# A change to a kernel

A Trainium2 kernel in raw Bass. Each change is traced through the code before it is run; then its result is given, and at the end why.

## The inputs

The reference program's inputs, by name, type and shape:

~~~text
x: float32 [8, 256, 128]
ctx_512: float32 [8, 64, 64]
L0_xattn_Wq: float32 [128, 128]
L0_xattn_bq: float32 [128]
L0_xattn_Wk: float32 [64, 128]
L0_xattn_bk: float32 [128]
L0_xattn_Wv: float32 [64, 128]
L0_xattn_bv: float32 [128]
L0_xattn_Wo: float32 [128, 128]
L0_xattn_bo: float32 [128]
L0_ffn_Wg: float32 [8, 128, 512]
L0_ffn_Wu: float32 [8, 128, 512]
L0_ffn_Wd: float32 [8, 512, 128]
~~~

## The kernel

This version passes the check below. Parts that the changes do not touch are left out, as marked.

~~~python
from contextlib import ExitStack
import concourse.bass as bass
from concourse import mybir
from concourse.alu_op_type import AluOpType as ALU
F32 = mybir.dt.float32
BF16 = mybir.dt.bfloat16
F16 = mybir.dt.float16
I32 = mybir.dt.int32
F32R = mybir.dt.float32r
ACT = mybir.ActivationFunctionType
AX = mybir.AxisListType
P = 128
# ... lines 13 to 18 left out
def build(nc, x, ctx_in, Wq, bq, Wk, bk, Wv, bv, Wo, bo, Wg, Wu, Wd, out):
    B, LQ, D = x.shape
    _, LK, DC = ctx_in.shape
    E, _, F = Wg.shape
    H = 16
    DH = D // H
    SCALE = float(DH) ** -0.5
    T = LQ // P
    NT = B * T
    R = 4
    J = H // R
    PAIRS = H // 2
    CB = 512 // LQ
    NC = B // CB
    CH = CB * LQ
    FT = F // P
    UN = E * FT
    KT_TILES = B * LK // P
    assert D == P and 2 * LK == P and FT == 4 and CH == 512 and NT == 16 and CB == 2 and UN == 32
    with ExitStack() as es:
        def sb(name, shape, dt=F32):
            return es.enter_context(nc.sbuf_tensor(name, shape, dt))
# ... lines 41 to 45 left out
        wv_sb = sb("wv_sb", [DC + 1, D])
# ... lines 47 to 61 left out
        steps = sb("steps", [P, 8])
# ... lines 63 to 74 left out
        xn = sb("xn", [P, 4, D])
        xn2 = sb("xn2", [P, T, D])
# ... lines 77 to 79 left out
        xh = sb("xh", [P, 2, CH], F16)
        xl = sb("xl", [P, 2, CH], F16)
        q_hi = sb("q_hi", [P, CB, LQ], F16)
        q_lo = sb("q_lo", [P, CB, LQ], F16)
        k_rows = sb("k_rows", [P, CB, R, LK], F32R)
        k_rows16 = sb("k_rows16", [P, B - CB, R, LK], F16)
        q_op16 = sb("q_op16", [P, CB, R, LQ], F16)
# ... lines 87 to 94 stand in the diff
        k_op = sb("k_op", [P, CB, R, J * LK], F32R)
# ... lines 96 to 103 stand in the diff
        wnormd = sb("wnormd", [3, 4])
        wexp = sb("wexp", [P, 3])
# ... lines 106 to 110 left out
        h32 = sb("h32", [P, 4, CH])
        hh = [sb(f"hh{u}", [P, CH], F16) for u in range(4)]
# ... lines 113 to 131 stand in the diff
        K0_BANK, V0_BANK, V1_BANK, XT0_BANK, MT0_BANK = 0, 1, 2, 7, 3
# ... lines 133 to 145 stand in the diff
        LAST = 21
        SILU = ((0, OFF[0][0] + 9), (OFF[0][1] + 13, UN + OFF[1][0] + 9), (2 * UN + OFF[2][1] + 13, NC * UN + FT))
        NS = NC * UN + FT
        def half(i):
            if i < NC * UN - FT:
                return slice(0, CH)
            return slice(0, LQ) if i < NC * UN else slice(LQ, CH)
# ... lines 153 to 167 left out
        def n_exp(b, r):
            return R * b + r + 1
# ... lines 170 to 176 left out
        s_ident, s_cst, s_krow, s_vz, s_vone, s_np, s_mask = (sem("identity_set"), sem("constants_set"), sem("key_rows_set"), sem("values_cleared"),
# ... lines 178 to 180 left out
        s_kh0, s_kl0, s_vsb = sem("first_k_hi_ready"), sem("first_k_lo_ready"), sem("values_copied")
        s_ms1, s_sh1 = sem("ln1_minus_mean"), sem("ln1_shift")
        s_kh, s_kl, s_kop, s_kc = sem("k_hi_ready"), sem("k_lo_ready"), [sem(f"k_operand_ready{i}") for i in range(2)], sem("chunk_keys_copied")
        s_v1, s_vr, s_v2, s_v3 = sem("v_part1"), sem("v_residue"), sem("v_part2"), sem("v_part3")
        s_st, s_mv, s_ve, s_rstd, s_xn = sem("ln1_stats"), sem("ln1_mean_var"), sem("ln1_var_eps"), sem("ln1_rstd"), sem("ln1_rows")
        s_xnT_ps, s_xnT, s_xbo = sem("xnT_in_psum"), sem("xnT_copied"), sem("x_plus_bo")
# ... lines 187 to 189 left out
        s_s_ps, s_nm, s_nmh, s_nml = sem("scores_in_psum"), sem("max_ready"), sem("max_hi"), sem("max_parts")
        s_nmT_ps, s_nmT = sem("maxT_in_psum"), sem("maxT_copied")
        s_st_ps, s_p, s_ph, s_pl = sem("shifted_in_psum"), sem("prob_ready"), sem("prob_hi"), sem("prob_lo")
        s_o_ps, s_rs, s_o = sem("out_in_psum"), sem("sums_inverted"), sem("out_normed")
        s_wo_ps, s_x1 = sem("wo_in_psum"), sem("x1_ready")
        s_ones_all, s_sums0, s_sq, s_sq_ps, s_bd, s_steps, s_ksc, s_scaled = (sem("ones_square_set"), sem("sums_cleared"), sem("squares_summed"), sem("square_sums_in_psum"),
# ... lines 196 to 274 left out
        def _(pool):
# ... lines 276 to 289 left out
            def add_bo(c):
# ... lines 291 to 293 left out
                pool.tensor_tensor(xbo[:, 4 * c:4 * c + 4, :], x_sb[:, 4 * c:4 * c + 4, :],
                                   bo_sb[:, :].unsqueeze(1).to_broadcast([P, 4, D]), ALU.add).then_inc(s_xbo, 1)
            def norm_rows(c, t):
# ... lines 297 to 300 left out
                pool.tensor_scalar(xn[:, t, :], x_sb[:, n, :], mv[:, n, 0:1], rstd[:, n:n + 1], ALU.subtract, ALU.mult).then_inc(s_xn, 1)
            def key_operand(b, h):
                src = k_rows[:, b, 2 * h:2 * h + 2, :].bitcast(F32) if b < CB else k_rows16[:, b - CB, 2 * h:2 * h + 2, :]
                pool.tensor_tensor(operands(b)[1][:, b % CB, 2 * h:2 * h + 2, :].rearrange("p r (j k) -> p r j k", j=J),
                                   src.unsqueeze(2).to_broadcast([P, 2, J, LK]),
                                   k_mask[:, :].unsqueeze(1).unsqueeze(3).to_broadcast([P, 2, J, LK]), ALU.mult).then_inc(s_kop[b % CB], 1)
            def max_low(b):
# ... lines 308 to 317 stand in the diff
                pool.tensor_scalar(vare2[:, n, 0:T], mv2[:, n, :, 1], EPS, None, ALU.add).then_inc(s_ve2, 1)
                pool.tensor_scalar(minus2[:, n, 0:T], mv2[:, n, :, 0], -1.0, None, ALU.mult).then_inc(s_ve2, 1)
                pool.wait_ge(s_ve2, 2 * b + 2)
                pool.tensor_tensor(rstd2[:, n, 0:T], vare2[:, n, 0:T], half_c[:, 0:T], ALU.pow).then_inc(s_rstd2, 1)
                pool.wait_ge(s_rstd2, b + 1)
                pool.tensor_tensor(shift2[:, n, 0:T], minus2[:, n, 0:T], rstd2[:, n, 0:T], ALU.mult).then_inc(s_sh2, 1)
            def second_shift():
                pool.tensor_scalar(minus1[:, :], mv[:, 4:8, 0], -1.0, None, ALU.mult).then_inc(s_ms1, 1)
# ... lines 326 to 406 stand in the diff
                pool.tensor_tensor(hl[i % 4][:, cols], h32[:, i % 4, cols], hh[i % 4][:, cols], ALU.subtract).then_inc(s_hl, 1)
            for c in range(NC):
# ... lines 409 to 418 stand in the diff
                        add_bo(1)
                    if c + 2 < NC:
# ... lines 421 to 430 left out
        def _(act):
            act.wait_ge(s_cst, 2)
            nc.scalar.activation(silu_c[:, :], half_c[:, :], ACT.Exp).then_inc(s_table, 1)
            act.wait_ge(s_ctxT_ps, 1)
            for m in range(2):
                nc.scalar.copy(ctxT[0:DC, :, m, :], ps[0:DC, 7, :].rearrange("p (b k) -> p b k", k=LK)).then_inc(s_ctxT, 1)
            act.wait_ge(s_wq, 16)
            nc.scalar.copy(w_op, wq_sb[:, :].rearrange("p (r a d) -> p r a d", r=R, a=1).to_broadcast([P, R, 3, 32])).then_inc(s_wop, 1)
            def squares(n, src, rows, scratch):
                nc.scalar.activation(scratch, src, ACT.Square, accum_out=sums[0:rows, n:n + 1]).then_inc(s_sq, 1)
# ... lines 441 to 443 left out
            squares(3, wq_sb[:, :], P, gated[1][:, KT_TILES * DC:KT_TILES * DC + D])
            def first_rows_T(b):
                act.wait_ge(s_xnT_ps, b + 1)
# ... lines 447 to 460 stand in the diff
                    act.wait_ge(s_xnT_ps, 2)
                nc.scalar.activation(xn[:, t, :], x_sb[:, 4 + t, :], ACT.Identity, scale=rstd[:, 4 + t:5 + t], bias=shift1[:, t:t + 1]).then_inc(s_xn, 1)
            def rows_T(c):
                act.wait_ge(s_xnT_ps, c + 2)
                nc.scalar.copy(xnT[:, :], ps[:, XT_BANK[c], :]).then_inc(s_xnT, 1)
            def first_query_high(b, r):
                act.wait_ge(s_q_ps, R * b + r + 1)
                nc.scalar.activation(q_op[0:96, b, r, :], ps[0:96, Q0_BANK[b][r], 0:LQ], ACT.Identity, bias=bq_op[0:96, r:r + 1]).then_inc(s_qh, 1)
            def query_high(c):
# ... lines 470 to 472 left out
                nc.scalar.activation(q_hi[:, :, :], ps[:, QC_BANK[c], :].rearrange("p (b q) -> p b q", q=LQ), ACT.Identity,
                                     bias=bq_s[:, 0:1]).then_inc(s_qch, 1)
            def shift_rows(b, r, bank):
                act.wait_ge(s_nmT_ps, b + 1)
                c0 = LQ * b if b < CB else 0
                if b < CB:
                    nc.scalar.copy(q_op[96:P, b % CB, r, :], ps[32 * r:32 * r + 32, bank, c0:c0 + LQ]).then_inc(s_nmT, 1)
                else:
                    nc.scalar.activation(q_op16[96:P, b % CB, r, :], ps[32 * r:32 * r + 32, bank, c0:c0 + LQ], ACT.Copy, scale=1.0 / A_TOP).then_inc(s_nmT, 1)
            def max_high(b):
                act.wait_ge(s_nm, n_max(b, R - 1))
                act.wait_ge(s_nmT_ps, b)
# ... lines 485 to 501 stand in the diff
                    act.wait_ge(s_x2_ps, b)
                for t in range(T):
                    nc.scalar.activation(xn2[:, t, :], x1[:, b * T + t, :], ACT.Identity, scale=rstd2[:, b % CB, t:t + 1],
                                         bias=shift2[:, b % CB, t:t + 1]).then_inc(s_xn2, 1)
            def rows_high(b):
                act.wait_ge(s_x2_ps, b + 1)
                c, n = b // CB, b % CB
                nc.scalar.activation(xh[:, c % 2, LQ * n:LQ * n + LQ], ps[:, X2_BANK[b], 0:LQ], ACT.Copy, scale=X_SCALE).then_inc(s_xh, 1)
            def weight_high(m, e):
                nc.scalar.activation(w16[:, m, e, :], w32[:, m, e, :], ACT.Copy, scale=wscale[:, m:m + 1]).then_inc(s_wh, 1)
            act.wait_ge(s_kT_ps, 1)
            nc.scalar.activation(k_rows[0:96, 0:CB, :, :], ps[0:96, K0_BANK, :].rearrange("p (b r k) -> p b r k", r=R, b=CB),
                                 ACT.Copy, scale=SCALE).then_inc(s_kh0, 1)
# ... lines 515 to 518 left out
            squares(1, wk_sb[:, :], DC + 1, gated[0][0:DC + 1, 0:D])
            act.wait_ge(s_wv, 32)
            squares(2, wv_sb[:, :], DC + 1, gated[0][0:DC + 1, D:2 * D])
# ... lines 522 to 527 left out
                first_query_high(1, r)
            for r in range(R):
# ... lines 530 to 545 stand in the diff
            act.wait_ge(s_table, 1)
            nc.scalar.activation(silu_c[:, :], half_c[:, :], ACT.Silu).then_inc(s_table, 1)
# ... lines 548 to 555 left out
            def gate(i, u):
                cols = half(i)
# ... lines 558 to 563 left out
                if with_silu(i):
                    nc.scalar.activation(sg[i % 2][:, cols], ps[:, u % 2, cols], ACT.Silu, scale=fac[:, 7:8]).then_inc(s_sg, 1)
                else:
                    nc.scalar.activation(sg[i % 2][:, :], ps[:, u % 2, :], ACT.Tanh, scale=fac[:, 0:1]).then_inc(s_sg, 1)
            def high(i):
# ... lines 569 to 571 left out
                cols = half(i)
                nc.scalar.copy(hh[i % 4][:, cols], h32[:, i % 4, cols]).then_inc(s_hh, 1)
            def y_out(c):
# ... lines 575 to 577 left out
                nc.scalar.activation(yT[:, :], ps[:, Y_BANK, :], ACT.Copy, scale=fac[:, 2:3]).then_inc(s_yT, 1)
            def last_y_out(n):
                first, last, bank = n_down(NC * UN - FT + FT * n)
                cols = half(first)
                act.wait_ge(s_d, last + 1)
                act.wait_ge(s_y_ps, NC)
                nc.scalar.activation(yT[:, cols], ps[:, bank, cols], ACT.Copy, scale=fac[:, 2:3]).then_inc(s_yT, 1)
            def attention(b, s):
                if s == 4:
                    max_high(b)
                if 7 <= s < 9:
                    shift_rows(b, 2 * (s - 7), S_BANK[b % 2])
# ... lines 590 to 596 stand in the diff
                    rows_high(b)
            for c in range(NC):
                for k in range(UN):
# ... lines 600 to 603 left out
                    if c + 2 < NC:
                        if k == OFF[c][1] + 13:
                            rows_T(c + 2)
# ... lines 607 to 623 left out
        def _(dve):
# ... lines 625 to 650 left out
            def key_parts(r):
                keys = ps[:, KR_BANK[r], 0:(B - CB) * LK].rearrange("p (b k) -> p b k", k=LK)
                dve.wait_ge(s_kT_ps, r + 2)
                dve.wait_ge(s_ksc, 1)
                nc.vector.tensor_scalar(k_rows16[0:96, :, r, :], keys[0:96], steps[0:96, 0:1], None, ALU.mult).then_inc(s_kh, 1)
                dve.wait_ge(s_kh, r + 1)
                nc.vector.scalar_tensor_tensor(out=k_rows16[64:96, :, r, :], in0=keys[64:96], scalar=steps[64:96, 0:1],
                                               in1=k_rows16[64:96, :, r, :], op0=ALU.mult, op1=ALU.subtract).then_inc(s_kl, 1)
            def first_key_operand(j):
                nc.vector.tensor_scalar(k_op[:, 0, :, LK * j:LK * j + LK], k_rows[:, 0, :, :].bitcast(F32), k_mask[:, j:j + 1], None,
                                        ALU.mult).then_inc(s_kop[0], 1)
            def first_query_low(b, r):
                dve.wait_ge(s_qh, R * b + r + 1)
                nc.vector.scalar_tensor_tensor(out=q_op[32:64, b, r, :], in0=ps[32:64, Q0_BANK[b][r], 0:LQ], scalar=bq_op[32:64, r:r + 1],
                                               in1=q_op[32:64, b, r, :].bitcast(F32), op0=ALU.add, op1=ALU.subtract).then_inc(s_ql, 1)
            def query_low(c):
                dve.wait_ge(s_qch, c)
                nc.vector.scalar_tensor_tensor(out=q_lo[:, :, :], in0=ps[:, QC_BANK[c], :].rearrange("p (b q) -> p b q", q=LQ),
                                               scalar=bq_s[:, 0:1], in1=q_hi[:, :, :], op0=ALU.add, op1=ALU.subtract).then_inc(s_qcl, 1)
            def row_max(b, r0, r1, bank):
                dve.wait_ge(s_s_ps, R * b + r1)
                n = r1 - r0
                nc.vector.tensor_reduce(nmax[:, :, r0:r1, :].rearrange("p t r j -> p r t j"),
                                        ps[:, bank:bank + n, :].rearrange("p r (t j k) -> p r t j k", t=T, j=J),
                                        AX.X, ALU.max, negate=True).then_inc(s_nm, 1)
            def max_parts(b):
                lo = nmax_parts[:, :, :, J:2 * J]
                dve.wait_ge(s_nm, n_max(b, R - 1))
# ... lines 679 to 683 left out
                nc.vector.tensor_tensor(lo, nmax[:, :, :, :], nmax_parts[:, :, :, 0:J], ALU.subtract).then_inc(s_nml, 1)
            def norm_out(b):
# ... lines 686 to 692 stand in the diff
                                                   op0=ALU.mult, op1=ALU.mult).then_inc(s_o, 1)
            def residual(b):
# ... lines 695 to 697 left out
                nc.vector.tensor_tensor(x1[:, b * T:b * T + T, :], ps[:, O_BANK[b], 0:LQ].rearrange("p (t d) -> p t d", t=T),
# ... lines 699 to 707 left out
            def rows_low(b):
                c, n = b // CB, b % CB
                dve.wait_ge(s_xh, b + 1)
                nc.vector.scalar_tensor_tensor(out=xl[:, c % 2, LQ * n:LQ * n + LQ], in0=ps[:, X2_BANK[b], 0:LQ], scalar=X_SCALE,
                                               in1=xh[:, c % 2, LQ * n:LQ * n + LQ], op0=ALU.mult, op1=ALU.subtract).then_inc(s_xl, 1)
            def weight_low(m, e):
                dve.wait_ge(s_wh, 3 * e + m + 1)
                nc.vector.scalar_tensor_tensor(out=w16[:, 3 + m, e, :], in0=w32[:, m, e, :], scalar=wscale[:, m:m + 1], in1=w16[:, m, e, :],
                                               op0=ALU.mult, op1=ALU.subtract).then_inc(s_wl, 1)
            def bounds_squared():
                dve.wait_ge(s_sq_ps, 1)
                nc.vector.tensor_scalar(bound2[:, :], ps[:, SH0_BANK[0][0], 0:4], 1e-24, 1e24, ALU.max, ALU.min).then_inc(s_bd, 1)
            def bounds():
                dve.wait_ge(s_bd, 1)
                nc.vector.tensor_scalar(bound[:, :].bitcast(I32), bound2[:, :].bitcast(I32), 24, 23, ALU.logical_shift_right, ALU.logical_shift_left).then_inc(s_bd, 1)
                dve.wait_ge(s_bd, 2)
                nc.vector.tensor_scalar(bound[:, :], bound[:, :], 2.0 ** 65, None, ALU.mult).then_inc(s_bd, 1)
                dve.wait_ge(s_bd, 3)
                nc.vector.reciprocal(inv_bound[:, :], bound[:, :]).then_inc(s_bd, 1)
                dve.wait_ge(s_bd, 4)
                nc.vector.tensor_scalar(steps[:, 0:1], inv_bound[:, 1:2], inv_bound[:, 0:1], A_TOP * SCALE, ALU.mult, ALU.mult).then_inc(s_ksc, 1)
            def scales():
                nc.vector.tensor_scalar(steps[:, 2:3], inv_bound[:, 3:4], A_TOP / 16.0, None, ALU.mult).then_inc(s_steps, 1)
                nc.vector.tensor_scalar(steps[:, 3:4], bound[:, 3:4], 16.0 / A_TOP ** 2, None, ALU.mult).then_inc(s_steps, 1)
                nc.vector.tensor_scalar(steps[:, 1:2], inv_bound[:, 2:3], inv_bound[:, 0:1], A_TOP, ALU.mult, ALU.mult).then_inc(s_steps, 1)
                nc.vector.tensor_scalar(steps[:, 5:6], bound[:, 2:3], bound[:, 0:1], 1.0 / A_TOP, ALU.mult, ALU.mult).then_inc(s_steps, 1)
                dve.wait_ge(s_steps, 4)
                nc.vector.tensor_scalar(steps[:, 4:5], bound[:, 0:1], bound[:, 1:2], steps[:, 3:4], ALU.mult, ALU.mult).then_inc(s_scaled, 1)
                nc.vector.tensor_scalar(wq_s[:, :], wq_sb[:, :], steps[:, 2:3], None, ALU.mult).then_inc(s_scaled, 1)
                nc.vector.tensor_scalar(bq_s[:, :], bq_sb[:, :], steps[:, 2:3], None, ALU.mult).then_inc(s_scaled, 1)
                nc.vector.tensor_scalar(wv_s[:, :], wv_sb[:, :], steps[0:DC + 1, 1:2], None, ALU.mult).then_inc(s_scaled, 1)
# ... lines 739 to 755 left out
            row_max(0, 2, 4, S0_BANK[0][2])
            max_parts(0)
# ... lines 758 to 773 stand in the diff
                nc.vector.tensor_tensor(gated[0][:, 0:3 * P].rearrange("p (m f) -> p m f", m=3), ps[:, GRAM_BANK, 0:3 * P].rearrange("p (m f) -> p m f", m=3),
                                        ident[:, :].unsqueeze(1).to_broadcast([P, 3, P]), ALU.mult).then_inc(s_gd, 1)
                dve.wait_ge(s_gd, 1)
                nc.vector.tensor_reduce(wnorm[:, :], gated[0][:, 0:3 * P].rearrange("p (m f) -> p m f", m=3), AX.X, ALU.add).then_inc(s_wn, 1)
# ... lines 778 to 799 left out
            def second_rows2():
                dve.wait_ge(s_rstd2, 2)
                dve.wait_ge(s_x2_ps, 1)
                for t in range(T):
# ... lines 804 to 812 stand in the diff
            factors()
            second_rows2()
# ... lines 815 to 819 left out
            def hidden(i, u):
                cols = half(i)
# ... lines 822 to 889 left out
        def _(pe):
            pe.wait_ge(s_ident, 1)
            def warm(count, bank):
                for _ in range(count):
                    nc.tensor.transpose(ps[:, bank, 0:P], ident[:, :], ident[:, :])
            warm(12, 5)
            pe.wait_ge(s_ctx, 16)
            for n in range(KT_TILES):
                mm = nc.tensor.transpose(ps[0:DC, 7, P * n:P * n + P], ctx_sb[:, n, :], ident[:, :])
            mm.then_inc(s_ctxT_ps, 1)
            warm(7, 5)
            def keys(r):
# ... lines 902 to 909 stand in the diff
                for t in range(T):
                    mm = nc.tensor.transpose(ps[:, XT0_BANK, LQ * b + P * t:LQ * b + P * t + P], xn[:, T * b + t, :], ident[:, :])
                mm.then_inc(s_xnT_ps, 1)
            def rows_T(c):
                pe.wait_ge(s_xn, 4 * c + 4)
                for t in range(4):
                    mm = nc.tensor.transpose(ps[:, XT_BANK[c], P * t:P * t + P], xn[:, t, :], ident[:, :])
                mm.then_inc(s_xnT_ps, 1)
            def first_queries(b, r):
                nc.tensor.matmul(ps[0:96, Q0_BANK[b][r], 0:LQ], w_op[:, r, :, :].rearrange("p a d -> p (a d)"), xnT[:, LQ * b:LQ * b + LQ],
                                 start=True, stop=True).then_inc(s_q_ps, 1)
            def queries(c):
                pe.wait_ge(s_xnT, c + 2)
                if c == 1:
                    pe.wait_ge(s_scaled, 4)
                nc.tensor.matmul(ps[:, QC_BANK[c], :], wq_s[:, :], xnT[:, :], start=True, stop=True).then_inc(s_qc_ps, 1)
            def scores(b, r, bank):
                i, (q, k) = b % 2, operands(b)
                for t in range(T):
                    mm = nc.tensor.matmul(ps[:, bank, J * LK * t:J * LK * t + J * LK], q[0:96, i, r, P * t:P * t + P], k[0:96, i, r, :],
                                          start=True, stop=True)
                mm.then_inc(s_s_ps, 1)
            def maxima_T(b, bank):
                pe.wait_ge(s_nml, b + 1)
                c0 = LQ * b if b < CB else 0
                for t in range(T):
                    mm = nc.tensor.transpose(ps[:, bank, c0 + P * t:c0 + P * t + P], nmax_parts[:, t, :, :].rearrange("p r c -> p (r c)"), ident[:, :])
                mm.then_inc(s_nmT_ps, 1)
            def shifted(b, r, bank):
                i, (q, k) = b % 2, operands(b)
                for a in range(2):
# ... lines 941 to 962 stand in the diff
                pe.wait_ge(s_o, b + 1)
                for t in range(T):
                    mm = nc.tensor.matmul(ps[:, O_BANK[b], D * t:D * t + D], oT[:, P * t:P * t + P], wo_sb[:, :], start=True, stop=True)
                mm.then_inc(s_wo_ps, 1)
            def rows2_T(b):
                pe.wait_ge(s_xn2, T * b + T)
                for t in range(T):
                    mm = nc.tensor.transpose(ps[:, X2_BANK[b], P * t:P * t + P], xn2[:, t, :], ident[:, :])
                mm.then_inc(s_x2_ps, 1)
            def weight_gram(n, m):
                pe.wait_ge(s_w[n][m], 16)
                for k in range(2 * FT):
                    w = w_top[:, m, 2 * (F * 2 * n + P * k) + 1:2 * (F * 2 * n + P * k) + 2 * P:2]
                    mm = nc.tensor.matmul(ps[:, GRAM_BANK, P * m:P * m + P], w, w, start=(n == 0 and m == 0 and k == 0), stop=(n == E // 2 - 1 and m == 2 and k == 2 * FT - 1))
                if n == E // 2 - 1 and m == 2:
                    mm.then_inc(s_gr_ps, 1)
            def weight_norms_T():
                pe.wait_ge(s_wn, 1)
                nc.tensor.transpose(ps[0:3, GRAM_BANK, 3 * P:4 * P], wnorm[:, :], ident[:, :]).then_inc(s_wnT_ps, 1)
# ... lines 982 to 987 left out
            for r in range(R):
                mm = nc.tensor.matmul(ps[0:96, K0_BANK, :].rearrange("p (b r k) -> p b r k", r=R, b=CB)[:, :, r, :], wk_op[:, r, :, :].rearrange("p a d -> p (a d)"), ctxT[:, 0:CB, 0, :],
# ... lines 990 to 999 left out
            for b in range(CB):
                mm = value_rows(b)
            mm.then_inc(s_v_ps, 1)
# ... lines 1003 to 1008 left out
            for r in range(R):
                if r == R - 1:
                    pe.wait_ge(s_vsb, 2)
                first_queries(1, r)
            pe.wait_ge(s_nm, 2)
# ... lines 1014 to 1016 left out
            nc.tensor.matmul(ps[:, SH0_BANK[0][0], 0:4], ones_all[:, :], sums[:, 0:4], start=True, stop=False)
            nc.tensor.matmul(ps[:, SH0_BANK[0][0], 0:1], ones3[0:1, :], ones3[0:1, 0:1], start=False, stop=False)
            nc.tensor.matmul(ps[:, SH0_BANK[0][0], 3:4], ones_all[:, :], sums[:, 4:5], start=False, stop=True).then_inc(s_sq_ps, 1)
            pe.wait_ge(s_kop[1], 2)
# ... lines 1021 to 1077 stand in the diff
                nc.tensor.matmul(dst, w16[:, 3 + m, e, cols], hi, start=False, stop=False)
            def low_product(dst, m, e, cols, lo, stop):
                return nc.tensor.matmul(dst, w16[:, m, e, cols], lo, start=False, stop=stop)
            def gate_up(i, c, e, u):
                cols, rows = slice(P * u, P * u + P), half(i)
# ... lines 1083 to 1099 left out
            def down(i):
                first, last, bank = n_down(i)
                c, e, u = min(i // UN, NC - 1), i % UN // FT if i < NC * UN else E - 1, i % FT
                if i == first and bank == Y_BANK and i > 0:
# ... lines 1104 to 1113 left out
                low_product(ps[:, bank, rows], 2, e, cols, hl[i % 4][:, rows], i == last).then_inc(s_d, 1)
            def rows_back(c):
                pe.wait_ge(s_yT, c + 1)
                pe.wait_ge(s_qcl, min(c + 2, NC - 1))
                for t in range(4):
                    mm = nc.tensor.transpose(ps[:, SH_BANK, P * t:P * t + P], yT[:, P * t:P * t + P], ident[:, :])
                mm.then_inc(s_y_ps, 1)
            def attention(b, s, c):
                if s == 0:
                    pe.wait_ge(s_nmT, R * (b - 1))
# ... lines 1124 to 1128 left out
                if s < 4:
                    if s > 0:
                        pe.wait_ge(s_nm, n_max(b, s - 1))
# ... lines 1132 to 1134 left out
                if s == 9:
                    pe.wait_ge(s_nmT, R * b + R)
                    if c > 0:
                        pe.wait_ge(s_y, c)
                if 9 <= s < 13:
# ... lines 1140 to 1147 stand in the diff
                if s == 17:
                    project(b)
                if s == 21:
                    rows2_T(b)
            for c in range(NC):
                pe.wait_ge(s_xh, CB * c + CB)
                for k in range(UN):
# ... lines 1155 to 1158 left out
                    if c + 2 < NC:
                        if k == OFF[c][1] + 13:
                            pe.wait_ge(s_p, n_exp(CB * c + CB + 1, R - 1))
                            rows_T(c + 2)
                        if k == OFF[c][1] + 15:
                            queries(c + 2)
# ... lines 1165 to 1168 left out
            def last_rows_back(n):
# ... lines 1170 to 1172 left out
                for t in range(T):
                    mm = nc.tensor.transpose(ps[:, LAST_BANK[n], P * t:P * t + P], yT[:, LQ * n + P * t:LQ * n + P * t + P], ident[:, :])
# ... lines 1175 to 1201 left out
~~~

## The check

Each version is built for the chip and then run in the instruction-level simulator with its race detector on. The run must end, and the outputs must be finite and agree with the reference within bounds. A version can fail by a data race, a semaphore race, a deadlock, NaN or inf, wrong values, a read of memory that it has not written, or a refusal by the build. The simulator fills memory that was never written with NaN and refuses most reads of bytes that still belong to an earlier tile.

## Change 1, to the kernel above

~~~diff
--- before.py
+++ after.py
@@ -87,8 +87,9 @@
         k_op16 = sb("k_op16", [P, CB, R, J * LK], F16)
         wq_s = sb("wq_s", [P, D])
         bq_s = sb("bq_s", [P, 1])
-        v_part = [sb(f"v_part{n}", [P, CB, PAIRS, 32], BF16) for n in range(3)]
-        v_part16 = [sb(f"v_part16_{n}", [P, B - CB, PAIRS, 32], F16) for n in range(2)]
+        v32 = sb("v32", [P, 2 * CB, R, 48])
+        v16 = [sb(f"v16_{n}", [P, B - 2 * CB, R, 48], F16) for n in range(2)]
+        v_ones32 = sb("v_ones32", [P, 48])
         wv_s = sb("wv_s", [DC + 1, D])
         v_ones = sb("v_ones", [P, 2, 32], BF16)
         q_op = sb("q_op", [P, CB, R, LQ], F32R)
@@ -96,8 +97,7 @@
         nmax = sb("nmax", [P, T, R, J])
         nmax_parts = sb("nmax_parts", [P, T, R, 32])
         prob = sb("prob", [P, R, 2 * LQ])
-        p_hi = sb("p_hi", [P, R, 2 * LQ], F16)
-        p_lo = sb("p_lo", [P, R, 2 * LQ], F16)
+        prob2 = sb("prob2", [P, R, 2 * LQ])
         r_sum = sb("r_sum", [P, LQ])
         oT = r_sum
         wnorm = sb("wnorm", [P, 3])
@@ -113,19 +113,21 @@
         hl = [sb(f"hl{u}", [P, CH], F16) for u in range(4)]
         yT = sb("yT", [P, CH])
         y_sb = [sb(f"y_sb{i}", [P, CH]) for i in range(2)]
+        p_parts = prob2[:, :, :].rearrange("p r q -> p (r q)").bitcast(F16).rearrange("p (n r q) -> p n r q", n=2, r=R)
         nmax_top = nmax_parts[:, :, :, :].rearrange("p t r c -> p (t r c)").bitcast(BF16).rearrange("p (t r c n) -> p t r c n", t=T, r=R, n=2)[:, :, :, 0:J, 1]
         w_top = w32[:, :, :, :].rearrange("p m e f -> p m (e f)").bitcast(BF16)
         def operands(b):
             return (q_op, k_op) if b < CB else (q_op16, k_op16)
-        def p_part(parts, b, r):
-            if b == 1:
-                return (hh, hl)[parts][r][:, :]
-            return (p_hi, p_lo)[parts][:, r, :]
+        def prob_of(b):
+            return prob2 if b < 2 * CB and b % 2 == 1 else prob
+        def n_part(b, r):
+            return R * (b - 2 * CB) + r + 1
+        def value_blocks(tile, j):
+            return tile.rearrange("p b r (a c) -> p (b r) a c", c=2 * DH)[LK * j:LK * j + LK, :, 0:3:2, DH * j:DH * j + DH]
         ctxT = h32[0:DC + 1, 0:2, :].rearrange("p a f -> p (a f)").rearrange("p (b m k) -> p b m k", b=B, m=2)
         w_op = h32[:, 3, 0:R * 96].rearrange("p (r a d) -> p r a d", r=R, a=3)
         wk_op = yT[0:DC + 1, 0:R * 96].rearrange("p (r a d) -> p r a d", r=R, a=3)
-        v_sb = y_sb[0][:, :].rearrange("p (b r d) -> p b r d", b=B, r=PAIRS)
-        v_res = y_sb[1][:, :].rearrange("p (b r d) -> p b r d", b=B, r=PAIRS)
+        v_sb = y_sb[0][:, 0:(B - 2 * CB) * D // 2].rearrange("p (g a d) -> p g a d", a=2, d=DH)
         ctx_sb = y_sb[0][:, 0:KT_TILES * DC].rearrange("p (n d) -> p n d", n=KT_TILES)
         ps = es.enter_context(nc.psum_tensor("ps", [P, 8, 512], F32))
         Y_BANK, SC_BANK, SH_BANK = 4, 5, 6
@@ -133,13 +135,13 @@
         Q0_BANK = ((3, 4, 5, 6), (0, 2, 7, 1))
         S0_BANK = ((3, 4, 5, 6), (4, 5, 1, 2))
         SH0_BANK = ((6, 0, 6, 0), (1, 2, 1, 2))
-        KR_BANK = (4, 7, 0, 6)
+        KR_BANK = (0, 6, 0, 6)
         GRAM_BANK = 5
         S_BANK = (SC_BANK, 7)
         P_BANK = (SH_BANK, SC_BANK)
         O_BANK = (7, 4) + (7,) * (B - CB)
         X2_BANK = (7, 4) + (SC_BANK, 7) * (NC - 1)
-        XT_BANK = (None, 6, SH_BANK, SH_BANK)
+        XT_BANK = (None, 1, SH_BANK, SH_BANK)
         QC_BANK = (None, 1, SH_BANK, SH_BANK)
         LAST_BANK = (SC_BANK, SH_BANK)
         OFF = ((2, 8),) + ((1, 7),) * (NC - 1)
@@ -308,10 +310,9 @@
                 pool.wait_ge(s_nmh, b + 1)
                 pool.tensor_tensor(nmax_parts[:, :, :, J:2 * J], nmax[:, :, :, :], nmax_parts[:, :, :, 0:J], ALU.subtract).then_inc(s_nml, 1)
             def prob_low(b, r):
-                pool.wait_ge(s_ph, n_exp(b, r))
-                if b >= CB:
-                    pool.wait_ge(s_o_ps, b)
-                pool.tensor_tensor(p_part(1, b, r), prob[:, r, :], p_part(0, b, r), ALU.subtract).then_inc(s_pl, 1)
+                pool.wait_ge(s_ph, n_part(b, r))
+                pool.wait_ge(s_o_ps, b)
+                pool.tensor_tensor(p_parts[:, 1, r, :], prob[:, r, :], p_parts[:, 0, r, :], ALU.subtract).then_inc(s_pl, 1)
             def root2(b):
                 n = b % CB
                 pool.wait_ge(s_mv2, T * b + T)
@@ -326,81 +327,52 @@
                 pool.wait_ge(s_ms1, 1)
                 pool.wait_ge(s_rstd, 3)
                 pool.tensor_tensor(shift1[:, :], minus1[:, :], rstd[:, 4:8], ALU.mult).then_inc(s_sh1, 1)
-            def value_block(tile, b0, b1, j, a, c0):
-                return tile[LK * j:LK * j + LK, b0:b1, :, :].rearrange("p b (g a) c -> p (b g) a c", a=2)[:, :, a, c0:c0 + DH]
-            def value_high(h, b0, b1, j, a):
-                n, c0 = 4 * h + 2 * j + a, 16 * a + DH * j
-                if n > 0:
-                    pool.wait_ge(s_v3, n)
-                pool.tensor_copy(value_block(v_part[0], b0, b1, j, a, c0), value_block(v_sb, b0, b1, j, a, 0)).then_inc(s_v1, 1)
-                pool.wait_ge(s_v1, n + 1)
-                pool.tensor_tensor(value_block(v_res, b0, b1, j, a, 0), value_block(v_sb, b0, b1, j, a, 0),
-                                   value_block(v_part[0], b0, b1, j, a, c0), ALU.subtract).then_inc(s_vr, 1)
-            def value_low(h, b0, b1, j, a):
-                n, c0 = 4 * h + 2 * j + a, 16 * a + DH * j
-                pool.wait_ge(s_vr, n + 1)
-                pool.tensor_copy(value_block(v_part[1], b0, b1, j, a, c0), value_block(v_res, b0, b1, j, a, 0)).then_inc(s_v2, 1)
-                pool.wait_ge(s_v2, n + 1)
-                pool.tensor_tensor(value_block(v_part[2], b0, b1, j, a, c0), value_block(v_res, b0, b1, j, a, 0),
-                                   value_block(v_part[1], b0, b1, j, a, c0), ALU.subtract).then_inc(s_v3, 1)
             def clear(n):
-                part = v_part[n] if n < 3 else v_part16[n - 3]
-                pool.memset(part[:, :, :, :].rearrange("p b r c -> p (b r c)").bitcast(F32), 0.0).then_inc(s_vz, 1)
-            def scaled_value_parts(j, a):
-                n, c0 = 4 + 2 * j + a, 16 * a + DH * j
-                pool.tensor_copy(value_block(v_part16[0], 0, B - CB, j, a, c0), value_block(v_sb, CB, B, j, a, 0)).then_inc(s_v1, 1)
-                pool.wait_ge(s_v1, n + 1)
-                pool.tensor_tensor(value_block(v_part16[1], 0, B - CB, j, a, c0), value_block(v_sb, CB, B, j, a, 0),
-                                   value_block(v_part16[0], 0, B - CB, j, a, c0), ALU.subtract).then_inc(s_v3, 1)
-                pool.wait_ge(s_v3, n + 1)
+                pool.memset((v32, v16[0], v16[1])[n][:, :, :, :], 0.0).then_inc(s_vz, 1)
+            def scaled_value_parts(j):
+                src = v_sb[LK * j:LK * j + LK, :, :, :]
+                pool.tensor_copy(value_blocks(v16[0][:, :, :, :], j), src).then_inc(s_v1, 1)
+                pool.wait_ge(s_v1, j + 1)
+                pool.tensor_tensor(value_blocks(v16[1][:, :, :, :], j), src, value_blocks(v16[0][:, :, :, :], j), ALU.subtract).then_inc(s_v3, 1)
+                pool.wait_ge(s_v3, j + 1)
             def attention(b, s):
                 if s == 4:
                     max_low(b)
-                if 9 <= s < 13:
+                if 9 <= s < 13 and b >= 2 * CB:
                     prob_low(b, s - 9)
                 if s == 18:
                     root2(b)
             pool.wait_ge(s_krow, 2)
-            for n in range(2):
-                clear(n)
+            clear(0)
             root(0, 2, 1)
             root(2, 4, 2)
-            clear(2)
-            for n in range(3, 5):
-                clear(n)
             pool.memset(nmax_parts[:, :, :, :], 0.0).then_inc(s_np, 1)
             pool.memset(v_ones[:, :, :].rearrange("p a c -> p (a c)").bitcast(F32), 0.0).then_inc(s_vone, 1)
-            pool.wait_ge(s_vone, 1)
+            pool.memset(v_ones32[:, :], 0.0).then_inc(s_vone, 1)
+            pool.wait_ge(s_vone, 2)
             for j in range(2):
                 for a in range(2):
-                    pool.wait_ge(s_vone, 2 * j + a + 1)
+                    pool.wait_ge(s_vone, 4 * j + 2 * a + 2)
                     pool.memset(v_ones[LK * j:LK * j + LK, a, 16 * a + DH * j:16 * a + DH * j + DH], 1.0).then_inc(s_vone, 1)
-            pool.wait_ge(s_vone, 5)
-            pool.wait_ge(s_vz, 5)
+                    pool.wait_ge(s_vone, 4 * j + 2 * a + 3)
+                    pool.memset(v_ones32[LK * j:LK * j + LK, 32 * a + DH * j:32 * a + DH * j + DH], 1.0).then_inc(s_vone, 1)
+            pool.wait_ge(s_vone, 10)
+            for n in range(1, 3):
+                clear(n)
             pool.wait_ge(s_mask, 2)
             pool.wait_ge(s_kl0, 1)
             pool.wait_ge(s_kop[0], J)
             for h in range(2):
                 key_operand(1, h)
-            for j in range(2):
-                pool.wait_ge(s_vsb, j + 1)
-                for a in range(2):
-                    value_high(0, 0, CB, j, a)
-                    value_low(0, 0, CB, j, a)
-            pool.wait_ge(s_v3, 4)
             add_bo(0)
-            for r in range(R):
-                prob_low(0, r)
             root(4, 8, 3)
             second_shift()
-            for r in range(R):
-                prob_low(1, r)
             root2(0)
+            root2(1)
             pool.wait_ge(s_kl, R)
             for b in range(CB, 2 * CB):
                 for h in range(2):
                     key_operand(b, h)
-            root2(1)
             def low(i):
                 cols = half(i)
                 pool.wait_ge(s_hh, i + 1)
@@ -409,10 +381,10 @@
                 for k in range(UN):
                     if c + k > 0:
                         low(c * UN + k - 1)
-                    if c == 0 and 1 <= k < 5:
-                        pool.wait_ge(s_vsb, (k - 1) // 2 + 3)
+                    if c == 0 and 1 <= k < 3:
+                        pool.wait_ge(s_vsb, 2 * k + 2)
                         pool.wait_ge(s_hl, k)
-                        scaled_value_parts((k - 1) // 2, (k - 1) % 2)
+                        scaled_value_parts(k - 1)
                     for b, s in pieces(c, k):
                         attention(b, s)
                     if c == 0 and k == 5:
@@ -447,14 +419,17 @@
                 nc.scalar.copy(xnT[:, LQ * b:LQ * b + LQ], ps[:, XT0_BANK, LQ * b:LQ * b + LQ]).then_inc(s_xnT, 1)
             def first_values_copy(j):
                 act.wait_ge(s_v_ps, 1)
+                act.wait_ge(s_vz, 1)
                 half = slice(LK * j, LK * j + LK)
-                nc.scalar.copy(v_sb[half, 0:CB, :, :].rearrange("p b r d -> p (b r) d"),
-                               ps[half, V0_BANK, 0:CB * D].rearrange("p (r c) -> p r c", c=2 * DH)[:, :, DH * j:DH * j + DH]).then_inc(s_vsb, 1)
+                nc.scalar.copy(value_blocks(v32[:, 0:CB, :, :], j),
+                               ps[half, V0_BANK, 0:CB * D].rearrange("p (g a c) -> p g a c", a=2, c=2 * DH)[:, :, :, DH * j:DH * j + DH]).then_inc(s_vsb, 1)
             def values_copy(j):
                 act.wait_ge(s_v_ps, 2)
                 half = slice(LK * j, LK * j + LK)
-                nc.scalar.copy(v_sb[half, CB:B, :, :].rearrange("p b r d -> p (b r) d"),
-                               ps[half, V1_BANK:V1_BANK + 2, 0:3 * D].rearrange("p n (r c) -> p n r c", c=2 * DH)[:, :, :, DH * j:DH * j + DH]).then_inc(s_vsb, 1)
+                nc.scalar.copy(value_blocks(v32[:, CB:2 * CB, :, :], j),
+                               ps[half, V1_BANK, 0:CB * D].rearrange("p (g a c) -> p g a c", a=2, c=2 * DH)[:, :, :, DH * j:DH * j + DH]).then_inc(s_vsb, 1)
+                nc.scalar.copy(v_sb[half, :, :, :],
+                               ps[half, V1_BANK + 1, 0:(B - 2 * CB) * D].rearrange("p (g a c) -> p g a c", a=2, c=2 * DH)[:, :, :, DH * j:DH * j + DH]).then_inc(s_vsb, 1)
             def second_rows(t):
                 if t == 0:
                     act.wait_ge(s_sh1, 1)
@@ -485,17 +460,18 @@
                 nc.scalar.copy(nmax_top, nmax[:, :, :, :]).then_inc(s_nmh, 1)
             def exps(b, r, bank):
                 act.wait_ge(s_st_ps, n_exp(b, r))
-                if b > 0:
-                    act.wait_ge(s_pl, n_exp(b - 1, r))
+                if CB <= b <= 2 * CB:
+                    act.wait_ge(s_o_ps, b - 1)
+                elif b > 2 * CB:
+                    act.wait_ge(s_pl, n_part(b - 1, r))
                 if b < CB:
-                    nc.scalar.activation(prob[:, r, :], ps[:, bank, :], ACT.Exp).then_inc(s_p, 1)
+                    nc.scalar.activation(prob_of(b)[:, r, :], ps[:, bank, :], ACT.Exp).then_inc(s_p, 1)
                 else:
-                    nc.scalar.activation(prob[:, r, :], ps[:, bank, :], ACT.Exp, scale=steps[:, 4:5]).then_inc(s_p, 1)
+                    nc.scalar.activation(prob_of(b)[:, r, :], ps[:, bank, :], ACT.Exp, scale=steps[:, 4:5]).then_inc(s_p, 1)
             def high_part(b, r):
                 act.wait_ge(s_p, n_exp(b, r))
-                if b >= CB:
-                    act.wait_ge(s_o_ps, b)
-                nc.scalar.copy(p_part(0, b, r), prob[:, r, :]).then_inc(s_ph, 1)
+                act.wait_ge(s_o_ps, b)
+                nc.scalar.copy(p_parts[:, 0, r, :], prob[:, r, :]).then_inc(s_ph, 1)
             def rows2(b):
                 act.wait_ge(s_sh2, b + 1)
                 if b > 0:
@@ -530,16 +506,14 @@
                 shift_rows(0, r, MT0_BANK)
             for r in range(R):
                 exps(0, r, SH0_BANK[0][r])
-                high_part(0, r)
             for r in range(R):
                 shift_rows(1, r, MT0_BANK)
             for r in range(R):
                 exps(1, r, SH0_BANK[1][r])
-                high_part(1, r)
             for t in range(4):
                 second_rows(t)
+            rows_T(1)
             rows2(0)
-            rows_T(1)
             act.wait_ge(s_scaled, 4)
             query_high(1)
             rows_high(0)
@@ -590,7 +564,8 @@
                     shift_rows(b, 2 * (s - 7) + 1, S_BANK[b % 2])
                 if 9 <= s < 13:
                     exps(b, s - 9, P_BANK[(s - 9) % 2])
-                    high_part(b, s - 9)
+                    if b >= 2 * CB:
+                        high_part(b, s - 9)
                 if s == 19:
                     rows2(b)
                 if s == 21:
@@ -686,7 +661,7 @@
                 dve.wait_ge(s_o_ps, b + 1)
                 nc.vector.reciprocal(r_sum[:, :], ps[:, O_BANK[b], LQ:2 * LQ]).then_inc(s_rs, 1)
                 dve.wait_ge(s_rs, b + 1)
-                if b < CB:
+                if b < 2 * CB:
                     nc.vector.tensor_tensor(oT[:, :], ps[:, O_BANK[b], 0:LQ], r_sum[:, :], ALU.mult).then_inc(s_o, 1)
                 else:
                     nc.vector.scalar_tensor_tensor(out=oT[:, :], in0=ps[:, O_BANK[b], 0:LQ], scalar=steps[:, 5:6], in1=r_sum[:, :],
@@ -758,16 +733,16 @@
             for r in range(R):
                 first_query_low(1, r)
             bounds_squared()
+            bounds()
             row_max(1, 0, 2, S0_BANK[1][0])
             row_max(1, 2, 4, S0_BANK[1][2])
             max_parts(1)
-            bounds()
             norm_stats(4, 8, s_x[2])
-            for r in range(R):
-                key_parts(r)
             norm_out(0)
+            key_parts(0)
             residual(0)
             norm2(0)
+            key_parts(1)
             scales()
             def weight_norms():
                 dve.wait_ge(s_gr_ps, 1)
@@ -804,9 +779,11 @@
                     nc.vector.tensor_scalar(xn2[:, t, :], x1[:, T + t, :], mv2[:, 1, t, 0:1], rstd2[:, 1, t:t + 1], ALU.subtract,
                                             ALU.mult).then_inc(s_xn2, 1)
             norm_out(1)
-            weight_norms()
+            key_parts(2)
             residual(1)
             norm2(1)
+            key_parts(3)
+            weight_norms()
             query_low(1)
             weight_norms_all()
             rows_low(0)
@@ -902,8 +879,8 @@
                 nc.tensor.matmul(ps[0:96, KR_BANK[r], 0:(B - CB) * LK], wk_op[:, r, :, :].rearrange("p a d -> p (a d)"), ctxT[:, CB:B, 0, :],
                                  start=True, stop=True).then_inc(s_kT_ps, 1)
             def value_rows(b):
-                bank, c0 = (V0_BANK, D * b) if b < CB else (V1_BANK + (b - CB) // 3, D * ((b - CB) % 3))
-                w = wv_sb if b < CB else wv_s
+                bank, c0 = (V0_BANK, D * b) if b < CB else (V1_BANK, D * (b - CB)) if b < 2 * CB else (V1_BANK + 1, D * (b - 2 * CB))
+                w = wv_sb if b < 2 * CB else wv_s
                 return nc.tensor.matmul(ps[:, bank, c0:c0 + D], ctxT[:, b, :, :].rearrange("p m k -> p (m k)"), w[:, :], start=True, stop=True)
             def first_rows_T(b):
                 pe.wait_ge(s_xn, T * b + T)
@@ -941,22 +918,27 @@
                     mm = nc.tensor.matmul(ps[:, bank, LQ * a:LQ * a + LQ], k[:, i, r, P * a:P * a + P], q[:, i, r, :], start=True, stop=True)
                 mm.then_inc(s_st_ps, 1)
             def values(b):
-                pe.wait_ge(s_ph, n_exp(b, R - 1))
-                pe.wait_ge(s_pl, n_exp(b, R - 1))
-                if b < CB:
-                    parts, i = v_part, b
-                    terms = [(part, n, a) for a in range(2) for part in range(2) for n in range(3)]
-                else:
-                    parts, i = v_part16, b - CB
-                    terms = [(part, n, a) for a in range(2) for part, n in ((0, 0), (0, 1), (1, 0))]
+                if b < 2 * CB:
+                    pe.wait_ge(s_p, n_exp(b, R - 1))
+                    for ones in range(2):
+                        for a in range(2):
+                            for r in range(R):
+                                w = v_ones32[:, 16 * a:16 * a + 32] if ones else v32[:, b, r, 16 * a:16 * a + 32]
+                                mm = nc.tensor.matmul(ps[32 * r:32 * r + 32, O_BANK[b], LQ * ones:LQ * ones + LQ], w, prob_of(b)[:, r, LQ * a:LQ * a + LQ],
+                                                      start=(a == 0), stop=(a == 1))
+                    mm.then_inc(s_o_ps, 1)
+                    return
+                pe.wait_ge(s_ph, n_part(b, R - 1))
+                pe.wait_ge(s_pl, n_part(b, R - 1))
+                terms = [(part, n, a) for a in range(2) for part, n in ((0, 0), (0, 1), (1, 0))]
                 for k, (part, n, a) in enumerate(terms):
                     for r in range(R):
-                        nc.tensor.matmul(ps[32 * r:32 * r + 32, O_BANK[b], 0:LQ], parts[n][:, i, 2 * r + a, :], p_part(part, b, r)[:, LQ * a:LQ * a + LQ],
-                                         start=(k == 0), stop=(k == len(terms) - 1))
+                        nc.tensor.matmul(ps[32 * r:32 * r + 32, O_BANK[b], 0:LQ], v16[n][:, b - 2 * CB, r, 16 * a:16 * a + 32],
+                                         p_parts[:, part, r, LQ * a:LQ * a + LQ], start=(k == 0), stop=(k == len(terms) - 1))
                 terms = [(part, a) for a in range(2) for part in range(2)]
                 for k, (part, a) in enumerate(terms):
                     for r in range(R):
-                        mm = nc.tensor.matmul(ps[32 * r:32 * r + 32, O_BANK[b], LQ:2 * LQ], v_ones[:, a, :], p_part(part, b, r)[:, LQ * a:LQ * a + LQ],
+                        mm = nc.tensor.matmul(ps[32 * r:32 * r + 32, O_BANK[b], LQ:2 * LQ], v_ones[:, a, :], p_parts[:, part, r, LQ * a:LQ * a + LQ],
                                               start=(k == 0), stop=(k == len(terms) - 1))
                 mm.then_inc(s_o_ps, 1)
             def project(b):
@@ -1021,57 +1003,60 @@
             for r in range(R):
                 pe.wait_ge(s_ql, R + (r + 1, R)[r // 2])
                 scores(1, r, S0_BANK[1][r])
-            for r in range(R):
+            for r in range(2):
                 pe.wait_ge(s_nmT, r + 1)
-                if r == 0:
-                    pe.wait_ge(s_bd, 1)
-                if r >= 2:
-                    pe.wait_ge(s_p, r - 1)
+                pe.wait_ge(s_bd, 1)
                 shifted(0, r, SH0_BANK[0][r])
-                if r >= 1:
-                    pe.wait_ge(s_nm, 3)
-                    weight_gram(0, r - 1)
+            pe.wait_ge(s_nm, 3)
+            weight_gram(0, 0)
+            for r in range(2, R):
+                pe.wait_ge(s_nmT, r + 1)
+                pe.wait_ge(s_p, r - 1)
+                shifted(0, r, SH0_BANK[0][r])
+            weight_gram(0, 1)
             maxima_T(1, MT0_BANK)
-            for r in range(2):
-                keys(r)
-            weight_gram(1, 0)
-            pe.wait_ge(s_p, R)
-            for r in range(2, R):
-                keys(r)
+            pe.wait_ge(s_vsb, 2)
+            pe.wait_ge(s_vone, 10)
+            values(0)
             for r in range(2):
                 pe.wait_ge(s_nmT, R + r + 1)
                 shifted(1, r, SH0_BANK[1][r])
-            pe.wait_ge(s_v3, 4)
-            pe.wait_ge(s_kl, 2)
-            values(0)
+            keys(0)
             for r in range(2, R):
                 pe.wait_ge(s_p, R + r - 1)
                 shifted(1, r, SH0_BANK[1][r])
-                weight_gram(1, r - 1)
-            weight_gram(2, 0)
+            keys(1)
+            weight_gram(0, 2)
+            weight_gram(1, 0)
+            values(1)
             pe.wait_ge(s_wo, 16)
             project(0)
+            weight_gram(1, 1)
+            pe.wait_ge(s_kl, 1)
+            keys(2)
+            rows_T(1)
+            weight_gram(1, 2)
+            pe.wait_ge(s_kl, 2)
+            keys(3)
+            weight_gram(2, 0)
+            project(1)
+            queries(1)
             for m in range(1, 3):
                 weight_gram(2, m)
-            pe.wait_ge(s_kl, R)
-            values(1)
-            rows_T(1)
-            for m in range(3):
-                weight_gram(3, m)
-            queries(1)
-            project(1)
-            weight_norms_T()
-            rows2_T(0)
-            pe.wait_ge(s_p, 2 * R)
             pe.wait_ge(s_scaled, 4)
             for b in range(CB, B):
                 mm = value_rows(b)
             mm.then_inc(s_v_ps, 1)
+            for m in range(3):
+                weight_gram(3, m)
+            rows2_T(0)
+            weight_norms_T()
+            warm(8, 0)
             weight_norms_spread()
             warm(8, 0)
             rows2_T(1)
             pe.wait_ge(s_qcl, 1)
-            pe.wait_ge(s_vsb, 4)
+            pe.wait_ge(s_vsb, 6)
             warm(12, 0)
             def high_products(dst, m, e, cols, hi, start):
                 nc.tensor.matmul(dst, w16[:, m, e, cols], hi, start=start, stop=False)
@@ -1140,8 +1125,8 @@
                     pe.wait_ge(s_p, n_exp(b, s - 9) - (2 if s > 10 else 1))
                     shifted(b, s - 9, P_BANK[(s - 9) % 2])
                 if s == 15:
-                    if b == CB:
-                        pe.wait_ge(s_v3, 8)
+                    if b == 2 * CB:
+                        pe.wait_ge(s_v3, 2)
                     if b % CB == 0:
                         pe.wait_ge(s_nmT, n_exp(b + 1, R - 1))
                     values(b)
~~~

### Trace

1. Hunks, in order.
 - Tiles: `v_part`, `v_part16`, `p_hi`, `p_lo` go; `v32`, `v16`, `v_ones32`, `prob2` come.
 - Views: `p_parts` aliases `prob2`; `prob_of`, `n_part`, `value_blocks` are new; `v_sb` shrinks.
 - Banks: `KR_BANK` becomes (0,6,0,6) and `XT_BANK[1]` becomes 1.
 - Pool: value splitting is reduced, `s_vone` now reaches 10, `s_vz` 3, `s_v3` 2, and `prob_low` runs only for b>=4.
 - ACT: value copies write `v32` (`s_vsb` reaches 6), `exps` has new waits, `rows_T(1)` moves before `rows2(0)`.
 - DVE: `norm_out` takes the plain path for b<4, and `bounds`, `key_parts`, `weight_norms` move.
 - PE: `values` is fp32 for b<4, and the prologue is reordered.

2. Sizes. LQ=256, CB=2, T=2, B=8, NC=4, D=128, LK=64, DH=8, R=4, J=4. Removed bytes per partition: 3072+6144+8192=17408. Added: 3072+3072+192+8192=14528. Space falls.

3. Do the value layouts agree? `value_blocks` splits 48 columns into three 16s and takes `0:3:2`, so values land at 0-15 and 32-47, offset 8j. `16 * a:16 * a + 32` reads 0-31 or 16-47, giving output rows 0-15 for a=0 and 16-31 for a=1. The source `(g a c)` with a=2, c=16 has g=8 for two batches, matching (b r)=8. For `v_sb`, 256 columns give g=16, and bank 3 gives 512/32=16. `v_ones32` uses 32a+8j, the same layout. The shapes match.

4. Are the zero columns of `v32` written before use? `clear(0)` raises `s_vz` to 1; ACT has `act.wait_ge(s_vz, 1)` before its copies, then PE waits `s_vsb` 2. All 128 partitions are covered by the memset and the order is transitive.

5. `s_vone`: two memsets give 2. The waits are 2,3 | 4,5 | 6,7 | 8,9, each equal to the increments so far, ending at 10. PE has `pe.wait_ge(s_vone, 10)`. No Pool instruction up to there needs late PE work in the printed lines.

6. `pool.wait_ge(s_vz, 5)` is gone: can `scaled_value_parts` overwrite `v16` while `clear(1)` or `clear(2)` runs? The Trainium skill (GPSIMD) warns that consecutive Pool instructions are no barrier between cores. Before the copy stands `pool.wait_ge(s_hl, k)`, which waits for Pool's own `low(k-1)`, issued after the clears. Each core takes instructions in order and an instruction completes only when all cores have finished, so that completion implies the clears are done. The Pool-side waits in `root2` come between as well. Closed.

7. `s_vsb`: first copies 1,2; `values_copy(0)` 3,4; `values_copy(1)` 5,6. Pool at k=1 waits 4 and at k=2 waits 6, the right halves. `s_v1` and `s_v3` wait for j+1: 1, then 2. PE waits `s_v3` 2 at b=4. A left-out wait on an older count of `s_v3` cannot be seen; no printed line asks for more than 2.

8. `prob` and `prob2`. b=0,2 use `prob`; b=1,3 use `prob2`; b>=4 use `prob` with `p_parts`. `exps(2)` waits `s_o_ps` 1, `exps(3)` 2, `exps(4)` 3: each is the last reader of that tile. `exps(5)` waits `s_pl` >= `n_part(4, r)`. `high_part(4)` and `prob_low(4)` wait `s_o_ps` 4, so `values(3)` has finished with `prob2` before the f16 parts overwrite it. `high_part(5)` waits 5, that is `values(4)`. The bitcast gives 4096 f16 = 2*4*512. Closed.

9. `values` for b<4: fp32 stationary [128,32] and fp32 moving [128,256]. `start=(a == 0)` for the sums clears the bits of the bank in each quadrant. Does that spoil the outputs? Both a terms of `ones=0` are issued before, and by the Trainium skill (PSUM) `first_mm` clears bits, not data. Different column tiles may share a bank. Every row of `prob` is written before `s_p` reaches `n_exp(b, R - 1)`. Closed.

10. Scaling. b=2,3 use `wv_sb`, unscaled, and plain `norm_out`; b>=4 use `wv_s` and `steps[:,5:6]`. `exps` keeps `steps[:,4:5]` for b>=2, the scale of the scores. Consistent.

11. PE prologue banks.
 - `shifted(0)`: banks 6,0,6,0. Bank 6 waits `s_bd` 1 (square sums read); the reuses wait `s_p` 1 and 2.
 - `weight_gram(0, 0)`, bank 5: `s_nm` 3 covers `row_max(1, 0, 2)` over banks 4,5. It remains the first gram, so its `start` precedes every other.
 - `maxima_T(1)`, bank 3: `s_nmT` 4 was waited, so ACT no longer reads the bank.
 - `values(0)`, bank 7: the queries there were read under `s_ql` 8. It waits `s_p` 4, which also frees banks 0 and 6 for `keys(0)` and `keys(1)`.
 - `keys(2)` waits `s_kl` 1 and `keys(3)` waits `s_kl` 2, the last reads of banks 0 and 6.
 - `values(1)`, bank 4: its scores were read before `s_nml` 2. It waits `s_p` 8, which frees banks 1,2,3.
 - `rows_T(1)` in bank 1 follows; `queries(1)` in the same bank waits `s_xnT` 3.
 - `value_rows`: bank 2 takes b=2,3 and bank 3 takes b=4..7, 512 columns.
 - `warm(8, 0)`: does it overwrite `keys(2)` under `key_parts(2)`? `weight_norms_T` waits `s_wn` 1, raised by DVE after `key_parts(3)`. Closed.

12. Is there a cycle? DVE: `norm_out(0)`, `key_parts(0)`, `residual(0)`, `norm2(0)`, `key_parts(1)`, `scales`, `norm_out(1)`, `key_parts(2)`, `residual(1)`, `norm2(1)`, `key_parts(3)`, `weight_norms`. PE supplies `values(0)`, `keys(0)`, `keys(1)`, `values(1)`, `project(0)`, `keys(2)`, `rows_T(1)`, `keys(3)`, `project(1)`, `queries(1)`, grams. `project(0)` needs only `norm_out(0)`; `keys(2)` needs `key_parts(0)`; `keys(3)` needs `key_parts(1)`, after `residual(0)`; `project(1)` needs `norm_out(1)`, all earlier in DVE order.

13. ACT: `rows_T(1)` needs PE `rows_T(1)`, which needs `second_rows` (ACT, earlier) and `s_kl` 1. `rows2(0)` needs Pool `root2(0)`. `query_high(1)` needs `queries(1)`; `rows_high(0)` needs `rows2_T(0)`, which follows the grams and does not wait on `weight_norms`. DVE `rows_low(0)` then passes, and `second_rows2` feeds `rows2_T(1)`. Pool `root2(1)` waits `norm2(1)`, which needs nothing from the later key operands. No cycle.

14. Main loop: banks 2,3 are freed by `s_vsb` 6. Banks 1 and 6 are freed by `s_qcl` 1, which DVE raises after `key_parts(3)`. `y_sb[0]` is rewritten only after products that wait on later `low` results, which Pool issues after `scaled_value_parts`. Closed as far as printed.

15. Forecast: no fault found. The riskiest new access is `p_parts` written over `prob2`, closed by `act.wait_ge(s_o_ps, b)` and its Pool twin. What remains is left-out waits on changed counts, and fp32 matmuls into 32-row column tiles, on whose legality the Trainium skill does not say anything against.

Verdict before the run: it passes the check (chance of passing: 82 in 100).

### Result

The version passed the check.

## Why change 1 passed

A near version failed with a data race:

~~~text
PsumBankConflict: PSUM bank conflict (core 0): DVE READ(ps) and the earlier PE WRITE(ps) both use PSUM bank 6, partitions 0-31, and nothing orders them: the earlier instruction is PE instruction #161 and engine DVE is only synchronized with PE instructions through #148.
Prior Instruction I-3084 :  PE Matmult out=[dt.float32@ps_set+3456:[[4096, 128], [1, 128]]] in=[dt.float32@ident_set:[[128, 128], [1, 128]], dt.float32@xn_set+384:[[512, 128], [1, 128]]] start_tensor_calc=True stop_tensor_calc=True is_transpose=True tile_size=(128, 128) tile_position=(0, 0)  update:S[xnT_in_psum]++1
[cut]
~~~

From that version to this one:

~~~diff
--- before.py
+++ after.py
@@ -142,5 +142,5 @@
         O_BANK = (7, 4) + (7,) * (B - CB)
         X2_BANK = (7, 4) + (SC_BANK, 7) * (NC - 1)
-        XT_BANK = (None, 6, SH_BANK, SH_BANK)
+        XT_BANK = (None, 1, SH_BANK, SH_BANK)
         QC_BANK = (None, 1, SH_BANK, SH_BANK)
         LAST_BANK = (SC_BANK, SH_BANK)
~~~

The place most easily broken is the PE prologue. After `pe.wait_ge(s_kl, 1)` come `keys(2)` in bank 0 and `rows_T(1)`; `pe.wait_ge(s_kl, 2)` comes only afterwards. At `rows_T(1)`, therefore, nothing shows that `key_parts(1)` has finished reading bank 6. `XT_BANK = (None, 1, SH_BANK, SH_BANK)` puts the transposes in bank 1, whose last readers, `exps(1)`, are covered by `s_p` 8 in `values(1)`. `queries(1)` then reuses bank 1 after `s_xnT` 3, and `keys(3)` reuses bank 6 after `s_kl` 2.

The near version differs only in `XT_BANK[1]` being 6. Its message names a transpose of `xn_set+384` into `ps_set+3456`, which is 6*512+384: the fourth transpose of `rows_T(1)`, PE #161. The DVE read is that of `key_parts(1)`: `key_parts(3)` also reads bank 6, but only after waiting for `keys(3)`, which PE issues after #161. Back from #161, four transposes, one `keys(2)` matmul and eight `weight_gram(1, 1)` matmuls leave #148 as the end of `project(0)`, which `residual(0)` likely awaits just before `norm2(0)` and `key_parts(1)`.

The kernel before the change also used bank 6, but issued `rows_T(1)` after `pe.wait_ge(s_kl, R)`. The message states the ordering rule; the Trainium skill's PSUM page also forbids two engines on one bank and quadrant at once.

The trace in hindsight. The forecast was right. Step 11 decided it: `s_p` 8 frees bank 1 for `rows_T(1)`, and `s_kl` 2 guards bank 6 for `keys(3)`. Step 15 ranked the `p_parts` alias over `prob2` as riskiest, while the near run broke at the bank choice that step 11 covers. Steps 5, 7, 14 and 15 rested partly on left-out lines: other waits on `s_vz`, `s_vone` and `s_v3`, and the later writes of `y_sb[0]`. The pass settles those doubts and the fp32 matmuls into 32-row column tiles for the build and simulator; on a chip they are not run.

To carry over. When a reordered prologue moves a PSUM write ahead of a semaphore wait, check that the wait already passed covers the last reader of the bank written; here `s_kl` 1 frees bank 0 but not bank 6.
